# Macaron block (FFN, attention, FFN): spread-DMA completion semaphores regrouped by operand buffer and head parity, and the PE's waits on the projection banks recounted

A Trainium2 kernel in raw Bass, reviewed for correctness before it was run.

## The reference

~~~python
import numpy as np
import jax
import jax.numpy as jnp
def _softmax(x, axis=-1):
    return jax.nn.softmax(x, axis=axis)
def _gelu(x):
    return jax.nn.gelu(x, approximate=True)
def _silu(x):
    return jax.nn.silu(x)
def _sigmoid(x):
    return jax.nn.sigmoid(x)
def _layernorm(x, axis=-1, eps=1e-05):
    m = jnp.mean(x, axis=axis, keepdims=True)
    v = jnp.var(x, axis=axis, keepdims=True)
    return (x - m) / jnp.sqrt(v + eps)
def _scatter_add(tgt, idx, src, axis=0):
    return tgt.at[idx].add(src)
def _segment_sum(src, seg, n):
    return jax.ops.segment_sum(src, seg, n)
kernel_name = 'mk_macaron_d1_jaxref_r8_1e36f4'
def setup_inputs(seed: int=0):
    np.random.seed(seed)
    _w = jnp.asarray
    def _L0_attn_setup():
        import jax, jax.numpy as jnp
        import numpy as np
        from math import sqrt
        DIM, RANK, NHEADS = (128, 64, 16)
        B, T = (2, 256)
        key = jax.random.key(seed)
        kx, kq, kk, kv = jax.random.split(key, 4)
        QK_a = sqrt(6.0 / (RANK + DIM))
        VO_a = sqrt(6.0 / (NHEADS * DIM + DIM))
        x = jax.random.normal(kx, (B, T, DIM), dtype=jnp.float32)
        Q = jax.random.uniform(kq, (NHEADS, RANK, DIM), jnp.float32, -QK_a, QK_a)
        K = jax.random.uniform(kk, (NHEADS, RANK, DIM), jnp.float32, -QK_a, QK_a)
        VO = jax.random.uniform(kv, (NHEADS, DIM, DIM), jnp.float32, -VO_a, VO_a)
        return {'x': x, 'Q': Q, 'K': K, 'VO': VO}
    _L0_attn_in = _L0_attn_setup()
    def _L0_ffn_setup():
        import jax, jax.numpy as jnp
        import numpy as np
        GROUP = 16
        EPS = 1e-05
        def _dequant(q, scale):
            w = q.astype(jnp.float32) / 7.5 - 1.0
            return w * jnp.repeat(scale, GROUP, axis=1)
        def _qlora_linear(x, q, scale, bias, la, lb):
            w = _dequant(q, scale)
            base = jnp.einsum('btd,od->bto', x, w) + bias
            lora = jnp.einsum('btr,or->bto', jnp.einsum('btd,rd->btr', x, la), lb)
            return base + lora
        def _layernorm(x, g, b):
            mu = jnp.mean(x, axis=-1, keepdims=True)
            var = jnp.mean(jnp.square(x - mu), axis=-1, keepdims=True)
            return (x - mu) * jax.lax.rsqrt(var + EPS) * g + b
        key = jax.random.key(seed)
        ks = jax.random.split(key, 6)
        D, R, B, T = (128, 32, 8, 512)
        x = jax.random.normal(ks[0], (B, T, D), dtype=jnp.float32)
        qweights = jax.random.randint(ks[1], (6, D, D), 0, 16, dtype=jnp.int32)
        scales = jax.random.uniform(ks[2], (6, D, D // GROUP), dtype=jnp.float32)
        biases = jax.random.normal(ks[3], (6, D), dtype=jnp.float32) * 0.02
        lora_a = jax.random.normal(ks[4], (6, R, D), dtype=jnp.float32) * 0.02
        lora_b = jax.random.normal(ks[5], (6, D, R), dtype=jnp.float32) * 0.02
        ln_gamma = jnp.ones((3, D), dtype=jnp.float32)
        ln_beta = jnp.zeros((3, D), dtype=jnp.float32)
        return {'x': x, 'qweights': qweights, 'scales': scales, 'biases': biases, 'lora_a': lora_a, 'lora_b': lora_b, 'ln_gamma': ln_gamma, 'ln_beta': ln_beta}
    _L0_ffn_in = _L0_ffn_setup()
    _d = {'L0_attn_x': _L0_attn_in['x'], 'L0_attn_Q': _L0_attn_in['Q'], 'L0_attn_K': _L0_attn_in['K'], 'L0_attn_VO': _L0_attn_in['VO'], 'L0_ffn_qweights': _L0_ffn_in['qweights'], 'L0_ffn_scales': _L0_ffn_in['scales'], 'L0_ffn_biases': _L0_ffn_in['biases'], 'L0_ffn_lora_a': _L0_ffn_in['lora_a'], 'L0_ffn_lora_b': _L0_ffn_in['lora_b'], 'L0_ffn_ln_gamma': _L0_ffn_in['ln_gamma'], 'L0_ffn_ln_beta': _L0_ffn_in['ln_beta']}
    _x0 = _d['L0_attn_x']
    _d['L0_attn_x'] = jax.random.normal(jax.random.fold_in(jax.random.key(seed), 1), (8, 512, 128), dtype=_x0.dtype)
    del _x0
    return _d
def reference(L0_attn_x, L0_attn_Q, L0_attn_K, L0_attn_VO, L0_ffn_qweights, L0_ffn_scales, L0_ffn_biases, L0_ffn_lora_a, L0_ffn_lora_b, L0_ffn_ln_gamma, L0_ffn_ln_beta):
    def _L0_attn_ref(x, Q, K, VO):
        import jax, jax.numpy as jnp
        import numpy as np
        from math import sqrt
        DIM, RANK, NHEADS = (128, 64, 16)
        B, T = (2, 256)
        dim = x.shape[-1]
        xq = jnp.einsum('btd,hrd->bthr', x, Q)
        xk = jnp.einsum('bud,hrd->buhr', x, K)
        scores = jnp.einsum('bthr,buhr->bthu', xq, xk) / sqrt(dim)
        attn = jax.nn.softmax(scores, axis=3)
        return jnp.einsum('bthu,bud,hde->bte', attn, x, VO)
    def _L0_ffn_ref(x, qweights, scales, biases, lora_a, lora_b, ln_gamma, ln_beta):
        import jax, jax.numpy as jnp
        import numpy as np
        GROUP = 16
        EPS = 1e-05
        def _dequant(q, scale):
            w = q.astype(jnp.float32) / 7.5 - 1.0
            return w * jnp.repeat(scale, GROUP, axis=1)
        def _qlora_linear(x, q, scale, bias, la, lb):
            w = _dequant(q, scale)
            base = jnp.einsum('btd,od->bto', x, w) + bias
            lora = jnp.einsum('btr,or->bto', jnp.einsum('btd,rd->btr', x, la), lb)
            return base + lora
        def _layernorm(x, g, b):
            mu = jnp.mean(x, axis=-1, keepdims=True)
            var = jnp.mean(jnp.square(x - mu), axis=-1, keepdims=True)
            return (x - mu) * jax.lax.rsqrt(var + EPS) * g + b
        h = x
        for blk in range(3):
            i0, i1 = (2 * blk, 2 * blk + 1)
            y = _qlora_linear(h, qweights[i0], scales[i0], biases[i0], lora_a[i0], lora_b[i0])
            y = _layernorm(y, ln_gamma[blk], ln_beta[blk])
            y = jax.nn.gelu(y, approximate=False)
            y = _qlora_linear(y, qweights[i1], scales[i1], biases[i1], lora_a[i1], lora_b[i1])
            h = y + h
        return h
    x = L0_attn_x
    x = x + 0.5 * _L0_ffn_ref(_layernorm(x, axis=-1), L0_ffn_qweights, L0_ffn_scales, L0_ffn_biases, L0_ffn_lora_a, L0_ffn_lora_b, L0_ffn_ln_gamma, L0_ffn_ln_beta)
    x = x + _L0_attn_ref(_layernorm(x, axis=-1), L0_attn_Q, L0_attn_K, L0_attn_VO)
    x = x + 0.5 * _L0_ffn_ref(_layernorm(x, axis=-1), L0_ffn_qweights, L0_ffn_scales, L0_ffn_biases, L0_ffn_lora_a, L0_ffn_lora_b, L0_ffn_ln_gamma, L0_ffn_ln_beta)
    return x
_drawn_inputs = setup_inputs
def setup_inputs(seed=0):
    import zlib
    import numpy as np
    out = dict(_drawn_inputs(seed))
    spreads = {'L0_ffn_ln_gamma': (1.0, 0.2), 'L0_ffn_ln_beta': (0.0, 0.1)}
    factors = {'L0_ffn_biases': 4.573, 'L0_ffn_lora_a': 5.124, 'L0_ffn_lora_b': 5.261}
    for name, (base, spread) in spreads.items():
        noise = np.random.default_rng([zlib.crc32(name.encode()), seed]).standard_normal(out[name].shape)
        drawn = base * np.exp(spread * noise) if base else spread * noise
        out[name] = jnp.asarray(drawn.astype(out[name].dtype))
    for name, factor in factors.items():
        out[name] = (out[name] * factor).astype(out[name].dtype)
    return out
~~~

## The kernel before

This version failed with a data race:

~~~text
PsumBankConflict: PSUM bank conflict (core 0): PE WRITE(ps) and the earlier DVE READ(ps) both use PSUM bank 5, partitions 0-31, and nothing orders them: the earlier instruction is DVE instruction #341 and engine PE is only synchronized with DVE instructions through #340. Two engines may not access one 2048-byte PSUM bank within the same 32-partition quadrant at the same time, reads included and whether or not their bytes overlap (here partitions 0-127 on DVE and 0-127 on PE): the bank is one single-ported RAM per partition and the hardware does not arbitrate. On trn2 the NEFF runs to completion and NRT reports TRAINIUM_NC_ERROR_TYPE_PSUM_COLLISION (NRT_EXEC_COMPLETED_WITH_ERR, code 1004), a colliding read can return corrupted data and a colliding Activation or DVE write is mostly dropped; measured for every pairing of a PE write, an Activation read or write and a DVE read or write in one block, clean across quadrants and across banks. Order the two with a semaphore wait, or put them on different banks. (neuron-cc's scheduler fences such pairs, in a pass concourse does not run; Tile serializes the accesses to each PSUM bank.)
Prior Instruction I-1613 : DVE TensorTensor wait:S[qh_ready]>=2 out=[dt.float16@pair_ops_set+2560:[[4096, 128], [1, 512]]] in=[dt.float32@ps_set+2560:[[4096, 128], [1, 512]], dt.float16@pair_ops_set+2048:[[4096, 128], [1, 512]]] op=AluOpType.subtract  update:S[ql_ready]++1
[cut]
~~~

Parts that the change does not touch are left out, as marked.

~~~python
import concourse.bass as bass
from concourse import mybir
from contextlib import ExitStack
F32 = mybir.dt.float32
F16 = mybir.dt.float16
I32 = mybir.dt.int32
ALU = mybir.AluOpType
ACT = mybir.ActivationFunctionType
AX = mybir.AxisListType
RMAX = bass.bass_isa.ReduceOp.max
def macaron(nc, x_d, q_d, k_d, vo_d, qw_d, sc_d, bias_d, la_d, lb_d, gam_d, bet_d, out_d):
    B, T, D = x_d.shape
    H = vo_d.shape[0]
    R = q_d.shape[1] // H
    NL = qw_d.shape[1]
    NB = NL // 2
    G = sc_d.shape[0]
    LR = la_d.shape[0]
    TT = T // 128
    NT = B * TT
    SG = B // 2
    GT = SG * TT
    NH = B * H
    RW = D + 1
    LN_EPS = 1e-5
    MAGIC = float(0x5F3759DF)
    EXPONENT = 0x7F800000
    ONE_BITS2 = float(254 << 23)
    QK_TOP = 2.0 ** -4
    VO_CLAMP = 2.0 ** 14
    ctx = ExitStack()
    with ctx:
        def sb(name, shape, dt=F32):
            return ctx.enter_context(nc.sbuf_tensor(name, shape, dt))
        def sem(name):
            return ctx.enter_context(nc.semaphore(name))
# ... lines 37 to 76 left out
        xhat = work_a[:, :, :].rearrange("p b (t d) -> p (b t) d", d=D)
        pair_ops = sb("pair_ops", [128, 2, 4, T], F16)
        RING = 4
        head_ops = sb("head_ops", [128, RING, 4, T], F16)
        q1 = head_ops[:, :, 0, :]
        q2 = head_ops[:, :, 1, :]
        k1 = head_ops[:, :, 2, :]
        k2 = head_ops[:, :, 3, :]
        mcol = sb("mcol", [128, 2, TT, 128], F16)
        M_ROWS = slice(R, R + 64, 32)
# ... lines 87 to 92 left out
        ps = ctx.enter_context(nc.psum_tensor("ps", [128, 8, 512], F32))
# ... lines 94 to 104 left out
        a_in = sem("a_in")
        consts = sem("consts")
        prep_pe = sem("prep_pe")
        prep_v = sem("prep_v")
        prep_a = sem("prep_a")
        prep_p = sem("prep_p")
        moments_ready = sem("moments_ready")
        xhat_v = sem("xhat_v")
        xhat_a = sem("xhat_a")
        pre_t = sem("pre_t")
        h_ready = sem("h_ready")
        lin1_done = sem("lin1_done")
        yc_ready = sem("yc_ready")
        sq_ready = sem("sq_ready")
        var_done = sem("var_done")
        rstd_ready = sem("rstd_ready")
        rb_done = sem("rb_done")
        z_ready = sem("z_ready")
        gl_ready = sem("gl_ready")
        lin2_done = sem("lin2_done")
        post_t = sem("post_t")
        x1_ready = sem("x1_ready")
        xnl_ready = sem("xnl_ready")
        xn_t = sem("xn_t")
        xnh_ready = sem("xnh_ready")
        xth_ready = sem("xth_ready")
        xsplit_done = sem("xsplit_done")
        out_sem = sem("out_sem")
        q_proj = sem("q_proj")
        k_proj = sem("k_proj")
        qh_ready = sem("qh_ready")
        ql_ready = sem("ql_ready")
        kh_ready = sem("kh_ready")
        kl_ready = sem("kl_ready")
        q2_spread = sem("q2_spread")
        spread_done = [sem("spread_even"), sem("spread_odd")]
        max_mm = sem("max_mm")
        max_red = sem("max_red")
        m_turned = sem("m_turned")
        m_ready = sem("m_ready")
        exp_done = sem("exp_done")
        phi_done = sem("phi_done")
        plo_done = sem("plo_done")
        av_half = sem("av_half")
        yh_ready = sem("yh_ready")
        yl_ready = sem("yl_ready")
        o_done = sem("o_done")
        o_added = sem("o_added")
        block = ctx.enter_context(nc.Block())
        late_ps = ps[:, 6, :]
        def wait_xhat(eng, u, c):
            if c < SG // 2:
                eng.wait_ge(xhat_v, u * (SG // 2) + c + 1)
            else:
                eng.wait_ge(xhat_a, (u - 1) * (SG // 2) + c + 1)
        class Link:
            def __init__(self):
                self.base, self.n = 0, 0
            def __call__(self, eng, ins, alone=False):
                self.n += 1
                ins.then_inc(vch, 1)
                if alone:
                    value = eng.to_reg(self.base + self.n)
                    eng.wait_ge(w_in, 16)
                    eng.wait_ge(vch, value)
                else:
                    eng.wait_ge(vch, self.base + self.n)
        @block.sync
        def _(sp):
            xv = x_d.rearrange("b (n p) d -> p (b n) d", p=128)
            def load_x(b):
                sp.dma_start(x[:, b * TT:(b + 1) * TT, :], xv[:, b * TT:(b + 1) * TT, :]).then_inc(x_in[b], 16)
            for b in range(SG):
                load_x(b)
            sp.dma_start(qw[:, :, :], qw_d).then_inc(w_in, 16)
            sp.dma_start(la[:, :, :], la_d).then_inc(w_in, 16)
            sp.dma_start(lb[:, :, :], lb_d).then_inc(w_in, 16)
            sp.dma_start(bias[:, :], bias_d).then_inc(w_in, 16)
            sp.dma_start(gam[:, :], gam_d).then_inc(w_in, 16)
            sp.dma_start(bet[:, :], bet_d).then_inc(w_in, 16)
            for b in range(SG, B):
                load_x(b)
            sp.dma_start(qk32[:, 0, :], q_d).then_inc(a_in, 16)
            sp.dma_start(qk32[:, 1, :], k_d).then_inc(a_in, 16)
            sp.dma_start(vo32[:, :, :], vo_d.rearrange("h d e -> d h e")).then_inc(a_in, 16)
            sp.dma_start(vo_last[:, :, :], vo_d[:, D - 1, :].partition_broadcast(128)).then_inc(a_in, 16)
            def spread(ready, ring, buf):
                def q_halves(e):
                    half = slice(64 * e, 64 * e + 64)
                    sp.dma_start(head_ops[0:64, ring + e, 0, :], pair_ops[half, buf, 0, :]).then_inc(spread_done[e], 16)
                    sp.dma_start(head_ops[64:128, ring + e, 0, :], pair_ops[half, buf, 0, :]).then_inc(spread_done[e], 16)
                def k_halves(e):
                    half = slice(64 * e, 64 * e + 64)
                    sp.dma_start(head_ops[0:64, ring + e, 2:4, :],
                                 pair_ops[half, buf, 2:3, :].to_broadcast([64, 2, T])).then_inc(spread_done[e], 16)
                def lows(e):
                    half = slice(64 * e, 64 * e + 64)
                    sp.dma_start(head_ops[64:128, ring + e, 2, :], pair_ops[half, buf, 3, :]).then_inc(spread_done[e], 16)
                    sp.dma_start(head_ops[0:64, ring + e, 1, :], pair_ops[half, buf, 1, :]).then_inc(q2_spread, 16)
                sp.wait_ge(qh_ready, ready)
                q_halves(0)
                sp.wait_ge(kh_ready, ready)
                k_halves(0)
                sp.wait_ge(ql_ready, ready)
                sp.wait_ge(kl_ready, ready)
                lows(0)
                q_halves(1)
                k_halves(1)
                lows(1)
            sp.wait_ge(prep_p, 9)
            spread(1, 0, 0)
            spread(2, 2, 1)
            with sp.Fori(0, NH // 4 - 1) as i:
                used = [sp.to_reg(8 * i + 4 * (j + 1)) for j in range(2)]
                ready = [sp.to_reg(2 * i + (j + 3)) for j in range(2)]
                for j in range(2):
                    sp.wait_ge(s_done, used[j])
                    spread(ready[j], 2 * j, j)
            ov = out_d.rearrange("b (n p) d -> p (b n) d", p=128)
            for b in range(B):
                sp.wait_ge(x1_ready, B + b + 1)
                sp.dma_start(ov[:, b * TT:(b + 1) * TT, :], x[:, b * TT:(b + 1) * TT, :]).then_inc(out_sem, 16)
            sp.wait_ge(out_sem, 16 * B)
        @block.gpsimd
        def _(pool):
            pool.memset(ident[:, :], 0.0).then_inc(prep_p, 1)
            pool.memset(mean_mat[:, :], 1.0 / D).then_inc(consts, 1)
            pool.memset(ones_col[:, :], 1.0 / D).then_inc(consts, 1)
            pool.wait_ge(prep_p, 1)
            pool.affine_select(out=ident[:, :], in_=ident[:, :], compare_op=ALU.not_equal, fill=1.0,
                               base=0, pattern=[[-1, 128]], channel_multiplier=1).then_inc(consts, 1)
            pool.wait_ge(a_in, 16 * 4)
            pool.tensor_tensor(vo32[:, :, :], vo32[:, :, :], vo_last[:, :, :], ALU.subtract).then_inc(prep_p, 1)
# ... lines 238 to 240 left out
            pool.wait_ge(prep_p, 5)
            pool.memset(head_ops[64:128, :, 1, :], 0.0).then_inc(prep_p, 1)
            pool.wait_ge(prep_p, 6)
            pool.memset(head_ops[64:128, :, 3, :], 0.0).then_inc(prep_p, 1)
            pool.wait_ge(prep_p, 7)
            pool.memset(head_ops[64:65, 0:RING:2, 3, :], 1.0).then_inc(prep_p, 1)
            pool.memset(head_ops[96:97, 1:RING:2, 3, :], 1.0).then_inc(prep_p, 1)
            pool.wait_ge(prep_v, 2)
            pool.wait_ge(prep_p, 9)
# ... lines 250 to 284 left out
        def _(act):
            act.dma_start(scl[0:16, :, :], sc_d[0].partition_broadcast(16)).then_inc(sc_in, 16)
            for s in range(1, G):
                act.dma_start(scl[16 * s:16 * s + 16, :, :], sc_d[s].partition_broadcast(16)).then_inc(sc_in, 16)
            act.wait_ge(consts, 3)
            nc.scalar.activation(ident16[:, :], ident[:, :], ACT.Copy).then_inc(prep_a, 1)
            def pre(f, s):
                for c in range(SG):
                    b = s * SG + c
                    act.wait_ge(pre_t, f * B + b + 1)
                    nc.scalar.activation(hT[:, b, :], bank[b], ACT.Copy).then_inc(h_ready, 1)
            def norm_apply(u, s, batches=range(SG // 2, SG)):
                act.wait_ge(moments_ready, u + 1)
                for c in batches:
                    for t in range(c * TT, (c + 1) * TT):
# ... lines 300 to 304 left out
            def centre(f, n, s):
                for c in range(SG):
                    b = s * SG + c
                    act.wait_ge(lin1_done, at(f, n, s, c))
                    nc.scalar.activation(work_a[:, b, :], bank[b], ACT.Identity,
                                         bias=bias_c[:, 2 * n:2 * n + 1]).then_inc(yc_ready, 1)
                    nc.scalar.activation(work_b[:, b, :], bank[b], ACT.Square,
                                         bias=bias_c[:, 2 * n:2 * n + 1]).then_inc(sq_ready, 1)
            def gelu(f, n, s):
                for c in range(SG):
                    b = s * SG + c
                    act.wait_ge(z_ready, at(f, n, s, c))
                    nc.scalar.activation(work_a[:, b, :], work_b[:, b, :], ACT.Gelu, scale=gam[:, n:n + 1],
                                         bias=bet[:, n:n + 1]).then_inc(gl_ready, 1)
            def weight_halves():
                act.wait_ge(prep_v, 3)
                for n in range(2):
                    nc.scalar.activation(w_hi[:, n, :], qk32[:, n, :], ACT.Identity, scale=inv2[:, n:n + 1])
                ins = nc.scalar.activation(vo_hi[:, :, 0:D], vo32[:, :, :], ACT.Identity, scale=inv2[:, 2:3])
                ins.then_inc(prep_a, 1)
                act.wait_ge(prep_a, 2)
                for n in range(2):
                    ins = nc.scalar.activation(qk32[:, n, :], qk32[:, n, :], ACT.Identity, scale=inv2[:, n:n + 1])
                ins.then_inc(prep_a, 1)
                nc.scalar.activation(vo_hi[:, :, D:D + 1].rearrange("p h a -> p (h a)"),
                                     ident[:, D - 1:D].to_broadcast([128, H]), ACT.Identity,
                                     scale=inv2[:, 2:3]).then_inc(prep_a, 1)
                nc.scalar.activation(vo32[:, :, :], vo32[:, :, :], ACT.Identity, scale=inv2[:, 2:3]).then_inc(prep_a, 1)
            def halves_tokens(u, b):
                wait_xhat(act, u, b % SG)
                tiles = slice(b * TT, (b + 1) * TT)
                nc.scalar.activation(xn_hi[:, tiles, 0:D - 1], xhat[:, tiles, 0:D - 1], ACT.Copy).then_inc(xnh_ready, 1)
            def halves_turned(b, src):
                act.wait_ge(xn_t, b + 1)
                nc.scalar.activation(xt_hi[:, b, :], src, ACT.Copy).then_inc(xth_ready, 1)
            def ffn(f):
# ... lines 341 to 343 left out
                if f == 0:
                    act.wait_ge(prep_v, 1)
                for n in range(NB):
                    centre(f, n, 0)
                    if n:
                        gelu(f, n - 1, 1)
                    else:
                        norm_apply(4 * f + 1, 1)
                        pre(f, 1)
                    gelu(f, n, 0)
                    centre(f, n, 1)
                    if f == 0 and n == 1:
                        weight_halves()
                gelu(f, NB - 1, 1)
                if f == 0:
                    norm_apply(2, 0)
                    for b in range(SG):
                        halves_turned(b, bank[b])
                    for b in range(SG):
                        halves_tokens(2, b)
            ffn(0)
            def q_high(pair, buf):
                act.wait_ge(q_proj, pair + 1)
                nc.scalar.activation(pair_ops[:, buf, 0, :], qj_ps, ACT.Copy).then_inc(qh_ready, 1)
            def k_high(pair, buf):
                act.wait_ge(k_proj, pair + 1)
                nc.scalar.activation(pair_ops[:, buf, 2, :], kj_ps, ACT.Copy).then_inc(kh_ready, 1)
            def row_max(pair, ring):
                act.wait_ge(m_turned, pair + 1)
                rows = qj_ps[64:128, :].rearrange("p (a t) -> p a t", a=1).to_broadcast([64, 2, T])
                nc.scalar.activation(q2[64:128, ring:ring + 2, :], rows, ACT.Copy).then_inc(m_ready, 1)
            def exps(k, par, a):
                act.wait_ge(s_done, 2 * k + (a + 1))
                nc.scalar.activation(p32[:, par, 2 * a:2 * a + 2, :], s_ps[a], ACT.Exp,
                                     scale=exp_scale[:, 0:1]).then_inc(exp_done, 1)
            def p_high(k, par, a):
                act.wait_ge(exp_done, 2 * k + (a + 1))
                nc.scalar.activation(p_hi[:, par, 2 * a:2 * a + 2, :], p32[:, par, 2 * a:2 * a + 2, :],
                                     ACT.Copy).then_inc(phi_done, 1)
            def y_high(k):
                act.wait_ge(av_half, 2 * k + 2)
                nc.scalar.activation(y_hi[:, :], y_ps, ACT.Copy).then_inc(yh_ready, 1)
            def pair_free(pair):
                act.wait_ge(spread_done[0], 64 * (pair - 1))
                act.wait_ge(spread_done[1], 64 * (pair - 1))
                act.wait_ge(q2_spread, 32 * (pair - 1))
                act.wait_ge(max_mm, 4 * (pair - 1))
            def slot(k, j, lo, hi):
                if lo >= -1 and hi + 1 < NH:
                    for a in range(2):
                        if lo + 1 >= 2:
                            act.wait_ge(plo_done, 2 * (k - 1) + (a + 1))
                        exps(k + 1, (j + 1) % 2, a)
                    if lo + 1 >= 2:
                        act.wait_ge(av_half, 2 * (k - 1) + 1)
                    p_high(k + 1, (j + 1) % 2, 0)
                if j % 2 == 0 and lo >= -2 and hi + 2 < NH:
                    row_max(2 * (k // 4 if quad[0] is None else quad[0]) + (j // 2 + 1), (j + 2) % 4)
                if lo >= -1 and hi + 1 < NH:
                    if lo + 1 >= 2:
                        act.wait_ge(av_half, 2 * (k - 1) + 2)
                    p_high(k + 1, (j + 1) % 2, 1)
                if j % 2 == 1 and hi + 5 < NH:
                    pair = 2 * (k // 4 if quad[0] is None else quad[0]) + ((j + 5) // 2)
                    if lo + 5 >= 4:
                        pair_free(pair)
                    q_high(pair, ((j + 5) // 2) % 2)
                    k_high(pair, ((j + 5) // 2) % 2)
                if 0 <= lo < SG:
                    halves_turned(SG + k, late_ps)
                if lo >= 0:
                    if lo >= 1:
                        act.wait_ge(o_done, k)
                    y_high(k)
            quad = [None]
            for k in range(-5, 4):
                slot(k, k % 4, k, k)
                if k == 0:
                    halves_tokens(3, SG)
                    norm_apply(3, 1, [2])
                if k == 1:
                    halves_tokens(3, SG + 1)
                    norm_apply(3, 1, [3])
                if k == 2:
                    halves_tokens(3, SG + 2)
                    halves_tokens(3, SG + 3)
            with act.Fori(1, NH // 4 - 2) as i:
                quad[0] = i
                for j in range(4):
                    slot(4 * i + j, j, 4 + j, NH - 12 + j)
            quad[0] = None
            for k in range(NH - 8, NH):
                slot(k, k % 4, k, k)
                if k == NH - 2:
                    norm_apply(4, 0)
            ffn(1)
        @block.vector
        def _(dve):
            link = Link()
            def rsqrt(src, y):
                link(dve, nc.vector.tensor_scalar(var[:, :], src, LN_EPS, None, ALU.add))
                link(dve, nc.vector.tensor_scalar(y.bitcast(I32), var[:, :].bitcast(I32), -0.5, MAGIC,
                                                  ALU.mult, ALU.add))
# ... lines 447 to 453 left out
            def weight_maxima():
# ... lines 455 to 458 left out
                link(dve, nc.vector.tensor_reduce(amax[:, 2:3], vo32[:, :, :].rearrange("p h d -> p (h d)"), AX.X,
                                                  ALU.max, apply_absolute_value=True))
                nc.vector.tensor_scalar(amax[:, 0:3], amax[:, 0:3], 1e-30, None, ALU.max).then_inc(prep_v, 1)
            def weight_scales():
                dve.wait_ge(prep_p, 10)
                link(dve, nc.vector.tensor_scalar(pow2[:, 0:3].bitcast(I32), pow2[:, 0:3].bitcast(I32), EXPONENT,
                                                  None, ALU.bitwise_and))
                link(dve, nc.vector.tensor_scalar(inv2[:, 0:3].bitcast(I32), pow2[:, 0:3].bitcast(I32), -1.0,
                                                  ONE_BITS2, ALU.mult, ALU.add))
                link(dve, nc.vector.tensor_scalar(inv2[:, 0:2], inv2[:, 0:2], QK_TOP, None, ALU.mult))
                link(dve, nc.vector.tensor_scalar(inv2[:, 2:3], inv2[:, 2:3], VO_CLAMP, 1.0 / VO_CLAMP,
                                                  ALU.min, ALU.max))
# ... lines 471 to 503 left out
            for b in range(2):
                half = slice(3 * b, 3 * b + 3)
                ins = nc.vector.tensor_tensor(
                    wt[:, half, :], ps[:, SG + b, 0:3 * D].rearrange("p (n d) -> p n d", n=3), wt[:, half, :], ALU.add)
                link(dve, ins)
            link(dve, nc.vector.tensor_reduce(wmean[:, :], wt[:, :, :], AX.X, ALU.add))
            link(dve, nc.vector.tensor_scalar(wmean[:, :], wmean[:, :], -1.0 / D, None, ALU.mult))
            for n in range(0, NL, 2):
                link(dve, nc.vector.tensor_scalar(wt[:, n, :], wt[:, n, :], wmean[:, n:n + 1], None, ALU.add))
            link(dve, nc.vector.tensor_copy(bias_c[:, :], bias[:, :]))
            nc.vector.tensor_tensor(bias_c[:, 0:NL:2], bias[:, 0:NL:2], ps[:, SG + 2, 0:NL:2],
# ... lines 515 to 543 left out
            def ffn(f):
                if f:
                    norm_stats([B - 1])
                else:
                    norm_stats(range(SG, B), loaded=True)
                norm_means(1)
# ... lines 550 to 578 left out
            ADD_LINKS = 1
            def q_low(pair, buf):
                dve.wait_ge(qh_ready, pair + 1)
                nc.vector.tensor_tensor(pair_ops[:, buf, 1, :], qj_ps, pair_ops[:, buf, 0, :],
                                        ALU.subtract).then_inc(ql_ready, 1)
            def k_low(pair, buf):
                dve.wait_ge(kh_ready, pair + 1)
                nc.vector.tensor_tensor(pair_ops[:, buf, 3, :], kj_ps, pair_ops[:, buf, 2, :],
                                        ALU.subtract).then_inc(kl_ready, 1)
            def reduce_max(unit, par, t):
                dve.wait_ge(max_mm, unit + 1)
                nc.vector.tensor_reduce(mcol[:, par, t, M_ROWS], s_ps[t % 2], AX.X, ALU.max,
                                        negate=True).then_inc(max_red, 1)
            def y_low(k):
                dve.wait_ge(yh_ready, k + 1)
                nc.vector.tensor_tensor(y_lo[:, :], y_ps, y_hi[:, :], ALU.subtract).then_inc(yl_ready, 1)
            def add_out(mine, k, batch):
                dve.wait_ge(o_done, k + 1)
                mine(dve, nc.vector.reciprocal(rinv[:, :].rearrange("p (a b) -> p a b", a=2), o_ps[:, :, :, D]))
                for t in range(TT):
                    row = x[:, bass.ds(batch * TT + t, 1), :].rearrange("p a d -> p (a d)")
                    ins = nc.vector.scalar_tensor_tensor(row, o_ps[:, t // 2, t % 2, 0:D], rinv[:, t:t + 1], row,
                                                         ALU.mult, ALU.add)
                ins.then_inc(o_added, 1)
            def slot(mine, i, k, j, lo, hi):
                if lo >= 1 and lo - 1 < NH:
                    if lo >= 2:
                        dve.wait_ge(o_added, k - 1)
                    add_out(mine, k - 1, (i * 4 + (j - 1)) // H)
                if lo >= -4 and hi + 4 < NH:
                    if j % 2 == 0 and lo >= 0:
                        dve.wait_ge(m_turned, 2 * i + (j // 2 + 1))
                    for a in range(2):
                        reduce_max(2 * k + (8 + a), (j // 2) % 2, 2 * (j % 2) + a)
                pair = 2 * i + (j + 5) // 2
                buf = ((j + 5) // 2) % 2
                if j % 2 == 1 and hi + 5 < NH:
                    if lo + 5 >= 4:
                        dve.wait_ge(spread_done[0], 64 * (pair - 1))
                        dve.wait_ge(spread_done[1], 64 * (pair - 1))
                        dve.wait_ge(q2_spread, 32 * (pair - 1))
                    q_low(pair, buf)
                    k_low(pair, buf)
                if 0 <= lo < SG:
                    split(SG + k, late_ps)
                if 0 <= lo and hi < NH:
                    y_low(k)
            for k in range(-5, 4):
                slot(link, k // 4, k, k % 4, k, k)
                if k == -4:
                    dve.wait_ge(x1_ready, B)
                    norm_stats(range(SG, B))
                    norm_means(1)
                if k == -2:
                    norm_sigmas(1)
                if k in (-1, 0):
                    norm_apply(1, [k + 1])
            start = link.base + link.n
            with dve.Fori(1, NH // 4 - 2) as i:
                mine = Link()
                mine.base = i * (4 * ADD_LINKS) + (start - 4 * ADD_LINKS)
                for j in range(4):
                    slot(mine, i, 4 * i + j, j, 4 + j, NH - 12 + j)
            link.base, link.n = start + (NH // 4 - 3) * 4 * ADD_LINKS, 0
            for k in range(NH - 8, NH + 1):
                slot(link, k // 4, k, k % 4, k, k)
                if k == NH - 4:
                    norm_stats(range(SG))
                if k == NH - 3:
                    norm_means(0)
                    norm_sigmas(0)
                if k == NH - 2:
                    norm_apply(0)
                    norm_stats(range(SG, B - 1))
            dve.wait_ge(o_added, NH)
            ffn(1)
        @block.tensor
        def _(pe):
# ... lines 657 to 662 left out
            ins.then_inc(prep_pe, 1)
            def turn(dst, src, done):
                for t in range(TT):
                    ins = nc.tensor.transpose(dst[:, t * 128:(t + 1) * 128], src(t), ident[:, :])
# ... lines 667 to 671 left out
            def pre(f, s):
                for c, b in batches(s):
                    wait_xhat(pe, 4 * f + s, c)
                    turn(bank[b], lambda t: xhat[:, b * TT + t, :], pre_t)
            def lin1(f, n, s):
                for c, b in batches(s):
                    pe.wait_ge(h_ready, f * (NB + 1) * B + (b + 1 if n == 0 else B + ((n - 1) * 2 + s) * SG + c + 1))
                    nc.tensor.matmul(bank[b], wt[:, 2 * n, :], hT[:, b, :], start=True, stop=True).then_inc(lin1_done, 1)
            def variance(f, n, s):
# ... lines 681 to 687 left out
            def spread_rstd(f, n, s):
                pe.wait_ge(rstd_ready, (f * NB + n) * 2 + s + 1)
                for c, b in batches(s):
                    for t in range(TT):
                        col = c * TT + t
                        ins = nc.tensor.matmul(bank[b][:, t * 128:(t + 1) * 128],
                                               rstd[:, s, col:col + 1].to_broadcast([128, 128]), ident[:, :],
                                               start=True, stop=True)
                    ins.then_inc(rb_done, 1)
# ... lines 697 to 701 left out
            def post(f, s):
                for c, b in batches(s):
                    pe.wait_ge(h_ready, f * (NB + 1) * B + B + ((NB - 1) * 2 + s) * SG + c + 1)
                    turn(bank[b], lambda t: hT[:, b, t * 128:(t + 1) * 128], post_t)
            def turn_xn(u, b, dst):
                wait_xhat(pe, u, b % SG)
                turn(dst, lambda t: xhat[:, b * TT + t, :], xn_t)
            def ffn(f):
                if f == 0:
                    pre(0, 0)
                    pe.wait_ge(prep_v, 1)
                for n in range(NB):
# ... lines 714 to 717 left out
                    if n:
                        lin2(f, n - 1, 1)
                    else:
                        pre(f, 1)
                    spread_rstd(f, n, 0)
# ... lines 723 to 736 left out
            def project(dst, which, col, batch, done):
# ... lines 738 to 743 left out
                nc.tensor.matmul(dst, lo, xh, start=False, stop=True).then_inc(done, 1)
            def maxima(buf, t):
                for e in range(2):
                    half = slice(64 * e, 64 * e + 64)
                    ins = nc.tensor.matmul(s_ps[t % 2][:, e, :], pair_ops[half, buf, 0, t * 128:(t + 1) * 128],
                                           pair_ops[half, buf, 2, :], start=True, stop=True)
                ins.then_inc(max_mm, 1)
            def turn_max(k, par):
                for t in range(TT):
                    ins = nc.tensor.matmul(qj_ps[:, t * 128:(t + 1) * 128], mcol[:, par, t, :], ident16[:, :],
                                           start=True, stop=True)
                ins.then_inc(m_turned, 1)
            def scores(k, ring, a):
                for u in (2 * a, 2 * a + 1):
                    keys = slice(u * 128, (u + 1) * 128)
                    nc.tensor.matmul(s_ps[a][:, u % 2, :], k1[:, ring, keys], q1[:, ring, :], start=True, stop=False)
                    ins = nc.tensor.matmul(s_ps[a][:, u % 2, :], k2[:, ring, keys], q2[:, ring, :],
                                           start=False, stop=True)
                ins.then_inc(s_done, 1)
            def weigh(par, a, batch):
                for u in (2 * a, 2 * a + 1):
                    row = bass.ds(batch * TT + u, 1)
                    xh = xn_hi[:, row, :].rearrange("p a d -> p (a d)")
                    xl = xn_lo[:, row, :].rearrange("p a d -> p (a d)")
                    nc.tensor.matmul(y_ps, xh, p_hi[:, par, u, :], start=(u == 0), stop=False)
                    nc.tensor.matmul(y_ps, xl, p_hi[:, par, u, :], start=False, stop=False)
                    ins = nc.tensor.matmul(y_ps, xh, p_lo[:, par, u, :], start=False, stop=(u == TT - 1))
                ins.then_inc(av_half, 1)
            def outputs(head):
                vh = vo_hi[:, bass.ds(head, 1), 0:RW].rearrange("p a d -> p (a d)")
                vl = vo_lo[:, bass.ds(head, 1), :].rearrange("p a d -> p (a d)")
                for t in range(TT):
                    cols = slice(t * 128, (t + 1) * 128)
                    o = o_ps[:, t // 2, t % 2, :]
                    nc.tensor.matmul(o, y_hi[:, cols], vh, start=True, stop=False)
                    nc.tensor.matmul(o[:, 0:D], y_hi[:, cols], vl, start=False, stop=False)
                    ins = nc.tensor.matmul(o, y_lo[:, cols], vh, start=False, stop=True)
                ins.then_inc(o_done, 1)
            QPB = H // 4
            def slot(i, k, j, lo, hi):
                ahead = 2 * i + (j + 5) // 2
                if lo >= -1 and hi + 1 < NH:
                    mine = 2 * i + (j + 1) // 2
                    pe.wait_ge(m_ready, mine + 1)
                    pe.wait_ge(spread_done[(j + 1) % 2], 64 * (mine + 1))
                    pe.wait_ge(q2_spread, 32 * (mine + 1))
                    for a in range(2):
                        if hi + 3 < NH:
                            pe.wait_ge(max_red, 2 * k + (7 + a))
                        else:
                            pe.wait_ge(exp_done, 2 * k + (1 + a))
                        scores(k + 1, (j + 1) % 4, a)
                if j % 2 == 0 and lo >= -2 and hi + 2 < NH:
                    pe.wait_ge(max_red, 2 * k + 8)
                    pe.wait_ge(ql_ready, projected(i, j))
                    turn_max(k + 2, (j // 2 + 1) % 2)
                if lo >= 1:
                    pe.wait_ge(yl_ready, k)
                    if lo >= 2:
                        pe.wait_ge(o_added, k - 1)
                    pe.wait_ge(kl_ready, projected(i, j))
                    if hi < SG:
                        pe.wait_ge(xsplit_done, SG + k)
                    outputs((4 * i + (j - 1)) % H)
                if 0 <= lo < NH:
                    pe.wait_ge(plo_done, 2 * k + 1)
                    weigh(j % 2, 0, i // QPB)
                if lo >= -4 and hi + 4 < NH:
                    if j % 2 == 0:
                        pe.wait_ge(qh_ready, 2 * i + (j // 2 + 3))
                        pe.wait_ge(kh_ready, 2 * i + (j // 2 + 3))
                    for a in range(2):
                        if lo >= -1:
                            pe.wait_ge(exp_done, 2 * k + (3 + a))
                        if lo >= -3:
                            pe.wait_ge(max_red, 2 * k + (7 + a))
                        maxima((j // 2) % 2, 2 * (j % 2) + a)
                if j % 2 == 1 and hi + 5 < NH:
                    if lo >= -1:
                        pe.wait_ge(m_ready, ahead - 1)
                    if lo >= -3:
                        pe.wait_ge(ql_ready, ahead)
                        pe.wait_ge(kl_ready, ahead)
                    quads = i + (j + 5) // 4
                    pj_head = (quads % QPB) * 4 + (j + 5) % 4
                    project(qj_ps, 0, pj_head * R, quads // QPB, q_proj)
                    if lo >= 1:
                        pe.wait_ge(o_added, k)
                    project(kj_ps, 1, pj_head * R, quads // QPB, k_proj)
                if 0 <= lo < SG:
                    if lo >= 1:
                        pe.wait_ge(o_added, k)
                    turn_xn(3, SG + k, late_ps)
                if 0 <= lo < NH:
                    pe.wait_ge(plo_done, 2 * k + 2)
                    weigh(j % 2, 1, i // QPB)
            def projected(i, j):
                n = 2 * i + ((j - 1) // 2 + 3)
                return n if not isinstance(n, int) else min(n, NH // 2)
            for k in range(-5, 4):
                slot(k // 4, k, k % 4, k, k)
                if k == -5:
                    pe.wait_ge(xsplit_done, SG)
                if k == -1:
                    pe.wait_ge(xnl_ready, SG)
            pe.wait_ge(xnl_ready, B)
            pe.wait_ge(xsplit_done, B)
            with pe.Fori(1, NH // 4 - 2) as i:
                for j in range(4):
                    slot(i, 4 * i + j, j, 4 + j, NH - 12 + j)
            for k in range(NH - 8, NH + 1):
                slot(k // 4, k, k % 4, k, k)
                if k == NH - 1:
                    pre(1, 0)
            ffn(1)
def kernel(**inputs):
    import numpy as np
    import concourse.bacc as bacc
    from concourse.bass_utils import run_bass_kernel_spmd
    a = {n: np.asarray(v) for n, v in inputs.items()}
    D = a["L0_attn_x"].shape[2]
    arrays = {
        "x": a["L0_attn_x"],
        "wq": a["L0_attn_Q"].transpose(2, 0, 1).reshape(D, -1),
        "wk": a["L0_attn_K"].transpose(2, 0, 1).reshape(D, -1),
        "wvo": a["L0_attn_VO"],
        "qweights": a["L0_ffn_qweights"].transpose(2, 0, 1),
        "scales": a["L0_ffn_scales"].transpose(2, 0, 1),
        "biases": a["L0_ffn_biases"].T,
        "lora_a": a["L0_ffn_lora_a"].transpose(1, 0, 2),
        "lora_b": a["L0_ffn_lora_b"].transpose(2, 0, 1),
        "ln_gamma": a["L0_ffn_ln_gamma"].T,
# ... lines 876 to 879 left out
    args = [nc.dram_tensor(n + "_dram", v.shape, mybir.dt.from_np(v.dtype), kind="ExternalInput").ap()
            for n, v in arrays.items()]
    out = nc.dram_tensor("out", a["L0_attn_x"].shape, F32, kind="ExternalOutput").ap()
# ... lines 883 to 886 left out
~~~

## The change

The attention pipeline projects Q and K for two heads at a time into a double-buffered `pair_ops`, and the SP queue spreads each pair into the four-slot ring `head_ops` for the score matmuls. The change gives each of the two buffers, and each head parity within it, its own completion semaphore. All five DMAs of one head then count 80 on one semaphore, and two pairs in flight never share a counter. It also recounts `projected`, so that the PE reuses the projection banks for the turned maxima and the outputs only after VectorE has read the latest projected pair.

~~~diff
--- before.py
+++ after.py
@@ -135,10 +135,9 @@
         qh_ready = sem("qh_ready")
         ql_ready = sem("ql_ready")
         kh_ready = sem("kh_ready")
         kl_ready = sem("kl_ready")
-        q2_spread = sem("q2_spread")
-        spread_done = [sem("spread_even"), sem("spread_odd")]
+        spread_done = [[sem("spread_a0"), sem("spread_a1")], [sem("spread_b0"), sem("spread_b1")]]
         max_mm = sem("max_mm")
         max_red = sem("max_red")
         m_turned = sem("m_turned")
         m_ready = sem("m_ready")
@@ -190,18 +189,18 @@
             sp.dma_start(vo_last[:, :, :], vo_d[:, D - 1, :].partition_broadcast(128)).then_inc(a_in, 16)
             def spread(ready, ring, buf):
                 def q_halves(e):
                     half = slice(64 * e, 64 * e + 64)
-                    sp.dma_start(head_ops[0:64, ring + e, 0, :], pair_ops[half, buf, 0, :]).then_inc(spread_done[e], 16)
-                    sp.dma_start(head_ops[64:128, ring + e, 0, :], pair_ops[half, buf, 0, :]).then_inc(spread_done[e], 16)
+                    sp.dma_start(head_ops[0:64, ring + e, 0, :], pair_ops[half, buf, 0, :]).then_inc(spread_done[buf][e], 16)
+                    sp.dma_start(head_ops[64:128, ring + e, 0, :], pair_ops[half, buf, 0, :]).then_inc(spread_done[buf][e], 16)
                 def k_halves(e):
                     half = slice(64 * e, 64 * e + 64)
                     sp.dma_start(head_ops[0:64, ring + e, 2:4, :],
-                                 pair_ops[half, buf, 2:3, :].to_broadcast([64, 2, T])).then_inc(spread_done[e], 16)
+                                 pair_ops[half, buf, 2:3, :].to_broadcast([64, 2, T])).then_inc(spread_done[buf][e], 16)
                 def lows(e):
                     half = slice(64 * e, 64 * e + 64)
-                    sp.dma_start(head_ops[64:128, ring + e, 2, :], pair_ops[half, buf, 3, :]).then_inc(spread_done[e], 16)
-                    sp.dma_start(head_ops[0:64, ring + e, 1, :], pair_ops[half, buf, 1, :]).then_inc(q2_spread, 16)
+                    sp.dma_start(head_ops[64:128, ring + e, 2, :], pair_ops[half, buf, 3, :]).then_inc(spread_done[buf][e], 16)
+                    sp.dma_start(head_ops[0:64, ring + e, 1, :], pair_ops[half, buf, 1, :]).then_inc(spread_done[buf][e], 16)
                 sp.wait_ge(qh_ready, ready)
                 q_halves(0)
                 sp.wait_ge(kh_ready, ready)
                 k_halves(0)
@@ -382,12 +381,11 @@
                                      ACT.Copy).then_inc(phi_done, 1)
             def y_high(k):
                 act.wait_ge(av_half, 2 * k + 2)
                 nc.scalar.activation(y_hi[:, :], y_ps, ACT.Copy).then_inc(yh_ready, 1)
-            def pair_free(pair):
-                act.wait_ge(spread_done[0], 64 * (pair - 1))
-                act.wait_ge(spread_done[1], 64 * (pair - 1))
-                act.wait_ge(q2_spread, 32 * (pair - 1))
+            def pair_free(pair, buf, uses):
+                act.wait_ge(spread_done[buf][0], 80 * uses)
+                act.wait_ge(spread_done[buf][1], 80 * uses)
                 act.wait_ge(max_mm, 4 * (pair - 1))
             def slot(k, j, lo, hi):
                 if lo >= -1 and hi + 1 < NH:
                     for a in range(2):
@@ -403,11 +401,12 @@
                     if lo + 1 >= 2:
                         act.wait_ge(av_half, 2 * (k - 1) + 2)
                     p_high(k + 1, (j + 1) % 2, 1)
                 if j % 2 == 1 and hi + 5 < NH:
-                    pair = 2 * (k // 4 if quad[0] is None else quad[0]) + ((j + 5) // 2)
+                    turn = k // 4 if quad[0] is None else quad[0]
+                    pair = 2 * turn + ((j + 5) // 2)
                     if lo + 5 >= 4:
-                        pair_free(pair)
+                        pair_free(pair, ((j + 5) // 2) % 2, turn + (j + 5) // 4)
                     q_high(pair, ((j + 5) // 2) % 2)
                     k_high(pair, ((j + 5) // 2) % 2)
                 if 0 <= lo < SG:
                     halves_turned(SG + k, late_ps)
@@ -613,11 +612,10 @@
                 pair = 2 * i + (j + 5) // 2
                 buf = ((j + 5) // 2) % 2
                 if j % 2 == 1 and hi + 5 < NH:
                     if lo + 5 >= 4:
-                        dve.wait_ge(spread_done[0], 64 * (pair - 1))
-                        dve.wait_ge(spread_done[1], 64 * (pair - 1))
-                        dve.wait_ge(q2_spread, 32 * (pair - 1))
+                        dve.wait_ge(spread_done[buf][0], 80 * (i + (j + 5) // 4))
+                        dve.wait_ge(spread_done[buf][1], 80 * (i + (j + 5) // 4))
                     q_low(pair, buf)
                     k_low(pair, buf)
                 if 0 <= lo < SG:
                     split(SG + k, late_ps)
@@ -784,10 +782,9 @@
                 ahead = 2 * i + (j + 5) // 2
                 if lo >= -1 and hi + 1 < NH:
                     mine = 2 * i + (j + 1) // 2
                     pe.wait_ge(m_ready, mine + 1)
-                    pe.wait_ge(spread_done[(j + 1) % 2], 64 * (mine + 1))
-                    pe.wait_ge(q2_spread, 32 * (mine + 1))
+                    pe.wait_ge(spread_done[((j + 1) // 2) % 2][(j + 1) % 2], 80 * (i + ((j + 1) // 4 + 1)))
                     for a in range(2):
                         if hi + 3 < NH:
                             pe.wait_ge(max_red, 2 * k + (7 + a))
                         else:
@@ -837,9 +834,9 @@
                 if 0 <= lo < NH:
                     pe.wait_ge(plo_done, 2 * k + 2)
                     weigh(j % 2, 1, i // QPB)
             def projected(i, j):
-                n = 2 * i + ((j - 1) // 2 + 3)
+                n = 2 * i + (j // 2 + 3)
                 return n if not isinstance(n, int) else min(n, NH // 2)
             for k in range(-5, 4):
                 slot(k // 4, k, k % 4, k, k)
                 if k == -5:
~~~

## The check

The check is the build for the chip, then a run in the instruction-level simulator with its race detector on. The run must end, and the outputs must be finite and agree with the reference within bounds. The ways it can end:

A. it passes
B. a data race: two accesses to the same memory (SBUF, PSUM or DRAM) that nothing orders, a PSUM bank conflict among them
C. a semaphore race: a wait that different increments can meet, or an increment or clear that is not ordered with a wait and can change what the wait sees
D. deadlock or hang: instructions wait on each other for ever, whether the build finds the cycle, the simulator stops, or the run times out
E. NaN or inf turns up in an output or on the way
F. wrong values: finite, but they differ from the reference by more than the check allows
G. a read of memory that was never written or still holds another tile's data, or an access out of bounds
H. the build refuses the kernel: no space, an operand or instruction that the hardware rules do not allow, or a check of the builder such as low-precision accumulation
I. the chip stops the program with an error

## The review, before the run

**The reported conflict, bank 5 (`qj_ps`).** `project` runs in odd slots for pair `2 * i + (j + 5) // 2`. `turn_max` overwrites the same bank in even slots.
- At j=0 the latest pair comes from j=3 of the previous quad. It is 2i+2, so `ql_ready` must reach 2i+3. At j=2 the latest pair is 2i+3, so 2i+4 is needed.
- The old formula gave 2i+2 and 2i+3, one short each time. The new `2 * i + (j // 2 + 3)` gives 2i+3 and 2i+4.
- Odd slots keep 2i+3 and 2i+4, which is right for `outputs`.
- At k=-2 the count is 2, at k=0 it is 3, and the tail is capped at 64 pairs.
- `q_low` waits on `qh_ready`, so ACT's read of the bank is covered too.

**Other reuse of bank 5.** `project` waits `m_ready >= ahead - 1`, which is the `row_max` of the preceding `turn_max`. After the last projection (k=121), the `turn_max` at k=124 follows `scores` in slot 123. That slot waited `m_ready >= 63`, so ACT's read for pair 62 is ordered.

**Spread counts.** Per buffer and parity: `q_halves` 2, `k_halves` 1, `lows` 2, so 5×16 = 80.
- PE: head h=4i+j+1 has pair parity `((j + 1) // 2) % 2` and use number i+(j+1)//4+1. This matches, from 80 at k=-1 to 2560 at head 127.
- ACT and DVE: pair P waits for pair P-2, which needs 80·(P//2). P//2 = i+(j+5)//4, as written.

**Mixed increments.** The Trainium skill's DMA page warns that two in-flight DMAs sharing a semaphore can fill each other's count.
- Pair P+2 uses pair P's semaphores, but SP first waits `s_done` ≥ 4(P+1). Those scores themselves waited for pair P's 80s.
- ACT's wait precedes the `qh_ready` that releases the next spread.
- DVE's wait on parity 0 may run beside the next `q_halves(0)`. By then the threshold has already been met by ordered increments.

**`pair_ops` reuse.** `pair_free` covers the DMAs and `max_mm >= 4 * (pair - 1)`. The low-half DMAs were issued after `ql_ready` and `kl_ready`, so DVE's reads are ordered transitively.

**`head_ops`.** The DMA's WAR is held by `s_done`. `row_max` writes partitions 64–127 of `q2` after `exps(k+1)` has waited past the scores of pair-2. Scores now wait for the q2 low DMA through the same 80.

**Banks 0–3.** `scores` waits `max_red` 2k+7+a, or `exp_done` in the tail. `maxima` waits `exp_done` 2k+3+a. `pre(1, 0)` comes after `plo_done` for the last head.

**Banks 4, 6, 7.** `weigh` follows `yl_ready`. `outputs` waits `o_added`, `kl_ready` and, early on, `xsplit_done`. The K projection waits `o_added`. The definition of `kj_ps` is not shown. It must avoid bank 6, because `turn_xn` writes `late_ps` directly after `project` at k=1 and k=3.

**Deadlock.** The stronger `turn_max` wait needs `q_low` from slot k-1. On DVE that precedes `y_low(k-1)`, and on ACT `q_high` precedes `y_high(k-1)`. Everything they need is issued by the PE in slot k-1 or earlier. Spread P needs scores only up to slot 2P-4 and is consumed at 2P-1.

**Build.** One more semaphore in total and fewer distinct wait expressions. `80 * (i + c)` multiplies a loop register by a number that is not a power of two. The old code multiplied by 64 in the same form, so lowering is expected.

**Numerics.** The arithmetic is unchanged. The same rounded maximum enters every score of a query and its denominator, so it cancels.

**Least trust.** The steady state after slot -2 is the weakest point, because the earlier run stopped at the first `turn_max`. The hidden Pool loop (low halves of P and of the tokens) and the unseen `kj_ps` bank cannot be verified here.

Chances: A 66%, B 11%, C 7%, D 5%, E 1%, F 5%, G 1%, H 3%, I 1%.

Forecast: A

## The result

The version passed the check. It also gave the right result on a Trainium2 chip.

## Why

The check passed, and the version also gave the right result on a Trainium2 chip. Several places could each have broken it.

**The projection bank.** The earlier report names the read: `wait:S[qh_ready]>=2`, input at `ps_set+2560`. Since 2560 = 5·512, that is bank 5, read by `q_low` for pair 1. VectorE issues that `q_low` in slot -3, right after the two `reduce_max` calls for units 2 and 3. The next PE write to the bank that needs it is the `turn_max` of slot -2.

There `pe.wait_ge(max_red, 2 * k + 8)` gives 4, which covers VectorE only through unit 3. The old `projected` gave 1, which covers only pair 0. This agrees with the report: PE synchronized through #340, the read being #341.

The new `n = 2 * i + (j // 2 + 3)` gives 2 in that slot, so the wait covers pair 1. For j=0 the count rises from 2i+2 to 2i+3, and for j=2 from 2i+3 to 2i+4. Odd slots are unchanged. The slip was the `j - 1` inside the floor division: it fits the odd slots, and lags one pair in the even slots, where `turn_max` uses it, as does `outputs` from slot 2 on.

**The stronger wait closes no cycle.** In code order, the holder, `q_low`, sits in VectorE's slot k-1, and the waiter, `turn_max`, in PE's slot k. What `q_low` needs from PE (`outputs`, `maxima`, `project`, and through ACT `scores` and `weigh`) PE issues in slot k-1 or earlier, ahead of the waiter. The run ended, as this predicts.

**Spread counts.** One head's spread makes five DMAs of 16 on one semaphore, 80 per use. PE's wait `80 * (i + ((j + 1) // 4 + 1))` is 80 at slot -1 for head 0 and 2560 at slot 126 for head 127. Each buffer carries 32 of the 64 pairs, and 32·80 = 2560. A quotient off by one would let scores start before the ring slot had landed, or wait for a use that never comes.

**One pair at a time on each semaphore.** Pair P+2 uses pair P's semaphores again. In SP's loop, `sp.wait_ge(s_done, used[j])` holds it until pair P's scores are done, and those scores waited for pair P's full counts on both parities. ACT waits in `pair_free` before `q_high` raises the `qh_ready` that releases the next spread.

VectorE's wait on parity 0 is the delicate one, since the next `q_halves(0)` and `k_halves(0)` may already be adding. By then ACT's wait has seen the value reached by pair P alone, so later increments cannot stand in for missing ones.

**What the evidence does not settle.** Before the change, SP issued pair 1's spread without waiting for pair 0's to land, and both pairs counted on `spread_even` and `spread_odd`. A wait for 64 could then be filled partly by pair 1. The earlier run stopped first on the bank conflict, so whether the detector would have flagged the old grouping is not shown. The recount alone, and the regrouping alone, are not run. Where `kj_ps` lies is inferred only from the waits around it.

## On a chip

The Trainium skill's page "PSUM — Partial Sum Buffer" states that the hardware does not arbitrate when two engines access one bank within one 32-partition quadrant at the same time, and that a read near the edge of the overlap can return wrong data even without the error being raised. A simulator pass leaves open whether the detector models every such pair as the chip does. This version did give the right result on a Trainium2 chip, but nothing shown says over how many runs.

## The review in hindsight

The review was right. The deciding step was the recount of the projection bank: "At j=0 the latest pair comes from j=3 of the previous quad. It is 2i+2, so `ql_ready` must reach 2i+3." It then checked all four values of j, the start and the cap at the tail.

The second step that mattered was finding the one VectorE wait that can overlap new increments, and closing it with "By then the threshold has already been met by ordered increments."

It asserted that the earlier run "stopped at the first `turn_max`" without counting it out. The count, `qh_ready>=2` as pair 1 projected in slot -3, bears that out. Its remaining doubt about `kj_ps` was fair, since the code printed gives only indirect evidence. Its account of VectorE's parity-0 wait leaves out the next `k_halves(0)`, which may also be adding, but the conclusion is the same.

## What to carry to other kernels

When a wait count is a formula in the loop index, evaluate it for every residue and at both ends, at each call site: a floor division that suits the odd slots can lag by one in the even ones. In a conflict report, the last instruction the waiting engine is synchronized through shows how far the existing waits reach. Give each DMA group that can be in flight its own semaphore and wait only for the group's full total. Then check that the next use of that semaphore is held back until the earlier total has been observed.
